# A change to a kernel

A Trainium2 kernel in raw Bass. Each change is traced through the code before it is run; then its result is given, and at the end why.

## The inputs

From the reference program:

~~~python
kernel_name = 'mk_hybrid_d2_jaxref_r8_ca6d5e'
~~~

The reference program's inputs, by name, type and shape:

~~~text
L0_attn_a_X: float32 [16, 256, 128]
L0_attn_a_W_q: float32 [128, 256]
L0_attn_a_W_k: float32 [128, 256]
L0_attn_a_W_v: float32 [128, 256]
L0_attn_a_W_o: float32 [256, 128]
L0_attn_a_lambda_q1: float32 [8, 16]
L0_attn_a_lambda_k1: float32 [8, 16]
L0_attn_a_lambda_q2: float32 [8, 16]
L0_attn_a_lambda_k2: float32 [8, 16]
L0_attn_a_rms_scale: float32 [32]
L0_attn_b_Wq: float32 [128, 128]
L0_attn_b_Wk: float32 [128, 128]
L0_attn_b_Wv: float32 [128, 128]
L0_attn_b_Wo: float32 [128, 128]
L0_ffn_gate_w: float32 [128, 8]
L0_ffn_gate_b: float32 [8]
L0_ffn_sh_w1: float32 [128, 512]
L0_ffn_sh_b1: float32 [512]
L0_ffn_sh_w2: float32 [512, 128]
L0_ffn_sh_b2: float32 [128]
L0_ffn_ew1: float32 [8, 128, 512]
L0_ffn_eb1: float32 [8, 512]
L0_ffn_ew2: float32 [8, 512, 128]
L0_ffn_eb2: float32 [8, 128]
L1_attn_a_Wq: float32 [128, 128]
L1_attn_a_bq: float32 [128]
L1_attn_a_Wk: float32 [128, 128]
L1_attn_a_bk: float32 [128]
L1_attn_a_Wv: float32 [128, 128]
L1_attn_a_bv: float32 [128]
L1_attn_b_gamma1: float32 [128]
L1_attn_b_W_in: float32 [384, 128]
L1_attn_b_conv_w: float32 [192, 1, 4]
L1_attn_b_conv_b: float32 [192]
L1_attn_b_W_gates: float32 [384, 192]
L1_attn_b_b_gates: float32 [384]
L1_attn_b_forget_base: float32 [192]
L1_attn_b_W_out: float32 [128, 192]
L1_attn_b_gamma2: float32 [128]
L1_attn_b_W_grow: float32 [512, 128]
L1_attn_b_W_shrink: float32 [128, 256]
L1_ffn_norm1_w: float32 [128]
L1_ffn_norm2_w: float32 [128]
L1_ffn_wq: float32 [128, 128]
L1_ffn_wk: float32 [128, 128]
L1_ffn_wv: float32 [128, 128]
L1_ffn_wo: float32 [128, 128]
L1_ffn_router_w: float32 [128, 8]
L1_ffn_sh_gate: float32 [128, 256]
L1_ffn_sh_up: float32 [128, 256]
L1_ffn_sh_down: float32 [256, 128]
L1_ffn_e_gate: float32 [8, 128, 256]
L1_ffn_e_up: float32 [8, 128, 256]
L1_ffn_e_down: float32 [8, 256, 128]
~~~

## The kernel

This version passes the check below. Parts that the changes do not touch are left out, as marked.

~~~python
from contextlib import ExitStack
import concourse.bass as bass
from concourse import mybir
F32 = mybir.dt.float32
F32R = mybir.dt.float32r
BF16 = mybir.dt.bfloat16
I32 = mybir.dt.int32
U32 = mybir.dt.uint32
ALU = mybir.AluOpType
ACT = mybir.ActivationFunctionType
AX = mybir.AxisListType.X
P = 128
D = 128
SEQ = 256
NSEQ = 16
TPS = SEQ // P
BLK = 512
TPB = BLK // P
# ... lines 19 to 21 left out
E = 8
NTOK = NSEQ * SEQ
NTT = NTOK // P
# ... lines 25 to 29 left out
EARLY = NBLK - 2
E_CONST = 2.718281828459045
BIG = 1e30
class Chain:
    def __init__(self, eng, sem, base):
        self.eng, self.sem, self.base, self.n = eng, sem, base, 0
    def __call__(self, ins):
        self.n += 1
        ins.then_inc(self.sem, 1)
        self.eng.wait_ge(self.sem, self.base + self.n)
# ... lines 40 to 43 left out
    def sb(self, name, shape, dt=F32):
        return self.ctx.enter_context(self.nc.sbuf_tensor(name, shape, dt))
    def bank(self, name, banks=1):
        return self.ctx.enter_context(self.nc.psum_tensor(name, [P, 512 * banks], F32))
    def sem(self, name):
        s = self.nc.alloc_semaphore(name)
        self.sems.append(s)
        return s
# ... lines 52 to 59 left out
def sparse_constants(nc, ctx, G):
    C = {}
    C["before"] = ctx.enter_context(nc.sbuf_tensor("before", [P, P], BF16))
    C["ones"] = ctx.enter_context(nc.sbuf_tensor("ones", [P, P], BF16))
    C["ids"] = ctx.enter_context(nc.sbuf_tensor("ids", [P, 2, NTT], F32))
    C["rank"] = ctx.enter_context(nc.sbuf_tensor("rank", [P, E], F32))
    C["eidx"] = ctx.enter_context(nc.sbuf_tensor("eidx", [P, E], F32))
    C["ebase"] = ctx.enter_context(nc.sbuf_tensor("ebase", [P, E], F32))
    C["thr"] = ctx.enter_context(nc.sbuf_tensor("thr", [P, CAP // TILE], F32))
    C["kidx"] = ctx.enter_context(nc.sbuf_tensor("kidx", [P, NTAB], F32))
    C["krow"] = ctx.enter_context(nc.sbuf_tensor("krow", [P, NTAB], F32))
    C["slot"] = ctx.enter_context(nc.sbuf_tensor("slot", [P, TILE // P], F32))
    C["e_one"] = ctx.enter_context(nc.sbuf_tensor("e_one", [P, E], F32))
    G["mean"] = ctx.enter_context(nc.sbuf_tensor("mean", [P, NT], F32))
    G["rs"] = ctx.enter_context(nc.sbuf_tensor("rs", [P, NT], F32))
    G["xs"] = [ctx.enter_context(nc.sbuf_tensor(f"xs{c}", [P, NTT, ROWW], F32)) for c in range(2)]
    G["gelu"] = {n: ctx.enter_context(nc.sbuf_tensor(f"gelu_{n}", [P] + s, F32))
                 for n, s in dict(gw=[E], gb=[E], b2=[D], bs1=[4], be1=[E, 4], ws1=[512], ws2=[4, D]).items()}
    G["swiglu"] = {n: ctx.enter_context(nc.sbuf_tensor(f"swiglu_{n}", [P] + s, F32))
                   for n, s in dict(gw=[E], nw=[1], ws1=[512], ws2=[2, D]).items()}
    G["consts_in"] = nc.alloc_semaphore("consts_in")
    G["C"] = C
    G["l2"] = ctx.enter_context(nc.sbuf_tensor("l2", [P, NTT, E], F32))
    G["d2"] = ctx.enter_context(nc.sbuf_tensor("d2", [P, NTT], F32))
    G["dst"] = ctx.enter_context(nc.sbuf_tensor("dst", [P, NTT, 2], U32))
# ... lines 85 to 87 left out
    G["XBUF"] = nc.dram_tensor("xbuf", (E * CAP, ROWW), F32, kind="Internal").ap()
    G["YBUF"] = nc.dram_tensor("ybuf", (2 * NTOK, D), F32, kind="Internal").ap()
class Router:
    def __init__(self, nc, st, tag, G, kind, tiles):
        self.G, self.gelu, self.T, self.K = G, kind == "gelu", tiles, G[kind]
        sb, sem = (lambda n, s, d=F32: st.sb(f"{tag}_{n}", s, d)), (lambda n: st.sem(f"{tag}_{n}"))
        T = tiles
        self.lg, self.o1, self.o2, self.cc, self.qv = [sb(n, [P, T, E]) for n in ("lg", "o1", "o2", "cc", "qv")]
        self.oh, self.prod = sb("oh", [P, T, 2, E]), sb("prod", [P, T, 2, E])
        self.r1, self.r2, self.r3 = [sb(n, [P, T]) for n in ("r1", "r2", "r3")]
        self.Mb, self.Msum, self.dstf = sb("Mb", [P, T, E], BF16), sb("Msum", [P, E]), sb("dstf", [P, T, 2])
        self.m_ready, self.dst_ready, self.route_step = [sem(n) for n in ("route_m", "route_dst", "route_step")]
    def per_tile(self, a):
        return a.unsqueeze(2).to_broadcast([P, self.T, E])
    def per_expert(self, a):
# ... lines 103 to 139 stand in the diff
        pe.matmul(pos, C["before"][:, :], self.Mb[:, :, :], start=True, stop=False)
        for t in range(self.T - 1):
# ... lines 142 to 155 stand in the diff
        out=G["XBUF"][:, :], out_offset=bass.IndirectOffsetOnAxis(ap=G["dst"][:, t, c:c + 1], axis=0),
        in_=G["xs"][c][:, t, :], in_offset=None).then_inc(sent, 16)
def sparse_expert_stage(nc, tag, kind, G, w):
    X, ident, C, XBUF, YBUF = G["X"], G["ident"], G["C"], G["XBUF"], G["YBUF"]
    gelu = kind == "gelu"
# ... lines 161 to 171 left out
    st = Stage(nc)
    sb, sem = (lambda n, s, d=F32: st.sb(f"{tag}_{n}", s, d)), (lambda n: st.sem(f"{tag}_{n}"))
    spare = sb("spare", [P, 1])
    mean, rs = G["mean"], G["rs"]
    xs, K = G["xs"], G[kind]
    gw, ws1, ws2 = K["gw"], K["ws1"], K["ws2"]
# ... lines 178 to 183 left out
    l2, d2 = G["l2"], G["d2"]
# ... lines 185 to 197 left out
    if gelu:
        gb, b2, bs1, be1 = K["gb"], K["b2"], K["bs1"], K["be1"]
# ... lines 200 to 206 left out
    outb, xtb, misc, posb = [st.bank(f"{tag}_{n}") for n in ("out", "xt", "misc", "pos")]
    sh_out, turn_bank = [outb, posb], [xtb, posb, misc, xtb]
    LATE = range(EARLY * TPB, NTT)
    NL = len(LATE)
    lp, pos, tot = misc[:, 0:NL * E], posb[:, 0:NL * E], posb[:, NL * E:NL * E + E]
# ... lines 212 to 214 left out
    sent = w["sent"]
    route = Router(nc, st, tag, G, kind, NL)
# ... lines 217 to 235 left out
    with st.block() as block:
# ... lines 237 to 294 left out
        def _(act):
            act.wait_ge(consts_in, NCONST)
            def turned(b):
# ... lines 298 to 358 left out
        def _(dve):
# ... lines 360 to 374 left out
            def add_base(b, step, n):
                dve.tensor_tensor(XB[:, b + 1, :, :], XB[:, b + 1, :, :], xs[0][:, b * TPB:(b + 1) * TPB, 0:D], ALU.add).then_inc(step, 1)
                dve.wait_ge(step, n + 1)
                dve.tensor_tensor(XB[:, b + 1, :, :], XB[:, b + 1, :, :], b2[:, :].unsqueeze(1).to_broadcast([P, TPB, D]), ALU.add).then_inc(step, 1)
# ... lines 379 to 390 left out
                    add_shared(n - 2)
            norm_late()
# ... lines 393 to 408 stand in the diff
            kb = lambda a: a.unsqueeze(2).to_broadcast([P, NTAB, E])
            eb = lambda a: a.unsqueeze(1).to_broadcast([P, NTAB, E])
# ... lines 411 to 420 left out
            dve.scalar_tensor_tensor(cB[:, :], stE[:, :], -float(TILE), C["ebase"][:, :], ALU.mult, ALU.add)
# ... lines 422 to 515 left out
            for q in range(4):
# ... lines 517 to 523 left out
                part = X[:, PAD + q * 8:PAD + (q + 1) * 8, :]
# ... lines 525 to 529 left out
        def _(pe):
# ... lines 531 to 556 left out
            def places():
                route.prefix(pe, 0, pos)
                for t in range(NL):
                    pe.matmul(tot, C["ones"][:, :], route.Mb[:, t, :], start=t == 0, stop=False)
                pe.matmul(tot, C["ones"][:, :], G["Mrun"][:, :], start=False, stop=True).then_inc(pos_psum, 1)
# ... lines 562 to 635 left out
def make_globals(nc, ctx):
    G = {}
    G["X"] = ctx.enter_context(nc.sbuf_tensor("X", [P, NT, D], F32))
    G["ident"] = ctx.enter_context(nc.sbuf_tensor("ident", [P, P], F32))
    return G
def init_globals(nc, G, x, wg, ws):
    st = Stage(nc)
# ... lines 643 to 645 left out
    X, ident, C = G["X"], G["ident"], G["C"]
    xs, gelu, swiglu, consts_in = G["xs"], G["gelu"], G["swiglu"], G["consts_in"]
# ... lines 648 to 709 left out
def gelu_args(a):
    return {k: a[f"L0_ffn_{k}"] for k in ("gate_w", "gate_b", "sh_w1", "sh_b1", "sh_w2", "sh_b2", "ew1", "eb1", "ew2", "eb2")} | {"eps": 1e-5}
def swiglu_args(a):
    return {"gate_w": a["L1_ffn_router_w"], "norm_w": a["L1_ffn_norm2_w"], "eps": 1e-6} | {k: a["L1_ffn_" + k] for k in ("sh_gate", "sh_up", "sh_down", "e_gate", "e_up", "e_down")}
def attention_stage(nc, tag, kind, G, w):
    X, Y, ident = G["X"], G.get("Y"), G["ident"]
    diff, full, masked = kind == "diff", kind == "full", kind != "full"
    NMAP, QUAD, NQ = 16, 4, 4
# ... lines 718 to 728 left out
    XS = X[:, :, :].rearrange("p (s t) d -> p s t d", t=TPS)
    YS = Y[:, :, :].rearrange("p (s t) d -> p s t d", t=TPS) if full else None
    S0 = PAD // TPS
    st = Stage(nc)
    sb, sem = (lambda n, s, d=F32: st.sb(f"{tag}_{n}", s, d)), (lambda n: st.sem(f"{tag}_{n}"))
# ... lines 734 to 741 left out
    split = not diff
# ... lines 743 to 757 left out
    credit = sb("credit", [P, 16])
    mean_next, rs_next = [G[n][:, :].rearrange("p (s t) -> p s t", t=TPS) for n in ("mean", "rs")]
    stats_next, mv_next, var_next, eps_next = sb("stats_next", [P, TPS, 6]), sb("mv_next", [P, TPS, 2]), sb("var_next", [P, TPS]), sb("eps_next", [P, TPS])
# ... lines 761 to 768 stand in the diff
        ss, sm, sm2, rr = [sb(n, [P, TPS * NV]) for n in ("ss", "sm", "sm2", "rr")]
        lamr = sb("lamr", [P, 4, NV * DH])
# ... lines 771 to 783 left out
    mbank, obank = st.bank(f"{tag}_mt"), st.bank(f"{tag}_ot")
# ... lines 785 to 794 left out
    next_step, mv_next_ready, next_chain, rs_next_ready = sem("next_step"), sem("mv_next_ready"), sem("next_chain"), sem("rs_next_ready")
    RA = 1 if diff else 0
    if split:
        before = ["T", "D", "QK0", "QK1", "QK2", "QK3", "V", "T1", "D1"]
# ... lines 799 to 801 left out
        before = ["T", "QK0", "QK1", "QK2", "QK3", "V", "T1", "QK0n"]
# ... lines 803 to 806 left out
    NP = NSEQ // 2
# ... lines 808 to 812 left out
    def use(i, p, name):
        starts = p == 1 and (not isinstance(i, int) or 1 <= i <= EARLY)
        return offset(i, p) + (routed_order if starts else order).index(name)
    def bank_of(i, p, name):
        starts = p == 1 and (not isinstance(i, int) or 1 <= i <= EARLY)
        return shared[(N0 + p * NM + (routed_order if starts else order).index(name)) % 2]
    lead_bank = {n: shared[k % 2] for k, n in enumerate(before)}
    NEND = offset(NP, 0)
# ... lines 821 to 849 stand in the diff
    with st.block() as block:
        @block.sync
        def _(sp):
# ... lines 853 to 857 left out
            if diff:
                for k, name in enumerate(("lambda_q1", "lambda_q2", "lambda_k1", "lambda_k2")):
                    sp.dma_start(lamr[:, k, :], w[name].rearrange("h d -> (h d)").unsqueeze(0).to_broadcast([P, NV * DH])).then_inc(w_in, 16)
# ... lines 861 to 873 left out
        def _(pool):
# ... lines 875 to 889 left out
            def next_root(b):
# ... lines 891 to 899 left out
                pool.tensor_tensor(rs_next[:, s, :], sq_next[:, :], half[:, 0:TPS], ALU.pow).then_inc(rs_next_ready, 1)
# ... lines 901 to 910 left out
            pool.memset(rows[:, :], 0.0)
# ... lines 912 to 919 stand in the diff
            if diff:
# ... lines 921 to 923 left out
            pool.memset(credit[:, 15:16], 0.0).then_inc(c_pool, 1)
# ... lines 925 to 931 left out
            pool.memset(credit[:, 14:15], 0.0).then_inc(c_pool, 1)
# ... lines 933 to 941 left out
            def causal(n, h, r):
                j = 2 - 2 * h
                pool.wait_ge(t_free, n * 2 + h + 2)
                for k in range(2):
                    keep = Pm[r][:, j + k, :].rearrange("p (c k) -> p c k", k=P)[:, 0::2, :]
                    last = pool.affine_select(out=keep, in_=keep, compare_op=ALU.is_ge, fill=0.0, base=0,
# ... lines 948 to 967 stand in the diff
                for g in range(NQ):
                    n = b * NQ + g
                    if masked:
                        causal(n, 0, g % 2)
                    if diff:
                        if g == 1:
                            root(b + 2)
                        elif g == 2:
# ... lines 976 to 990 stand in the diff
                        causal(n, 1, g % 2)
# ... lines 992 to 998 stand in the diff
                            sends += 1
            if full:
# ... lines 1001 to 1009 left out
            pool.wait_ge(rs_next_ready, NSEQ + 3)
        @block.scalar
        def _(act):
            def take(m, out, in_, **how):
# ... lines 1014 to 1016 left out
                act.activation(out, in_, ACT.Identity, **how).then_inc(misc_read, 1)
            def x_turned(m, misc):
                take(m, xT[:, :], misc[:, 0:SEQ], scale=insc[:, :] if full else 1.0)
            def dense(m, n, misc):
                act.wait_ge(misc_full, m + 1)
                act.activation(high[:, :], misc[:, :], ACT.Identity).then_inc(dense_high, 1)
# ... lines 1023 to 1038 left out
            def products(n):
                act.wait_ge(p_used, n + 2)
                act.activation(OT[:, :], obank[:, 0:NS * SEQ], ACT.Identity).then_inc(ot_read, 1)
            def context(n, g, k):
                act.wait_ge(ob_full, n + 1)
                if g == 0:
                    act.wait_ge(norm_chain, k * NNORM + 3) if diff else act.wait_ge(ctx_ready, k + 1)
# ... lines 1046 to 1064 left out
            else:
                quads(lead["QK0n"], 0, 1, lead_bank["QK0n"])
# ... lines 1067 to 1079 stand in the diff
                for t in range(TPS):
                    last = act.activation(squares_next[:, t, :], YS[:, b + S0 - 2, t, :], ACT.Square, accum_out=ssq_next[:, t:t + 1])
# ... lines 1082 to 1087 left out
            def pair(i, starts, ends):
                for p in range(2):
                    b = i * 2 + p
                    for g in range(NQ):
# ... lines 1092 to 1094 left out
                        if full and g == 0:
                            squares_of_next(b, offset(i, p))
# ... lines 1097 to 1102 stand in the diff
                        if starts and p == 1 and g == 0 and not diff:
                            route_turned(i - 1, 0, use(i, p, "RT0"), bank_of(i, p, "RT0"))
# ... lines 1105 to 1113 left out
                            if starts and p == 1:
                                route_copied(i - 1, 0)
# ... lines 1116 to 1123 stand in the diff
                            if split:
                                dense(use(i, p, "D"), b + 2, bank_of(i, p, "D"))
                            else:
                                quads(use(i, p, "QK0"), 0, p, bank_of(i, p, "QK0"))
                        if ends and p == 0 and g == 0:
                            route_copied(i - 2, 1)
# ... lines 1130 to 1136 stand in the diff
            context(NSEQ * NQ, 3, None)
            ctx_turned(NEND, tail_bank[0])
# ... lines 1139 to 1142 left out
        def _(dve):
            for j, s in enumerate([s_free, t_free, p_used, o_free, mt_read, rs_next_ready] + [p_masked] * masked):
                dve.memset(credit[:, j:j + 1], 0.0).then_inc(s, 1)
# ... lines 1146 to 1154 left out
            def norm(b):
# ... lines 1156 to 1158 left out
                last.then_inc(xhat_ready if full else xn_ready, 1)
            def norm2(b):
                dve.wait_ge(xhat_ready, b + 1)
# ... lines 1162 to 1171 stand in the diff
                dve.wait_ge(dense_high, n + 1)
                dve.wait_ge(misc_read, m)
                dve.tensor_tensor(low[:, :], misc[:, :], high[:, :].bitcast(F32), ALU.subtract).then_inc(misc_read, 1)
# ... lines 1175 to 1192 left out
            else:
                dve.memset(credit[:, 13:14], 0.0).then_inc(started, 1)
# ... lines 1195 to 1207 left out
            if diff:
                dve.wait_ge(started, 1)
                dve.reduce_sum(lams[:, :], lamp[:, :, :].rearrange("p a (h d) -> p (a h) d", d=DH), AX).then_inc(w_step, 1)
# ... lines 1211 to 1251 left out
            def context(k):
# ... lines 1253 to 1256 left out
                else:
                    dve.wait_ge(norm_chain, k + 1)
                    dve.tensor_tensor(ctx[:, :, :].rearrange("p t (h d) -> p t h d", d=DV), O[:, :, :, 0:DV],
                                      rec[:, :, :].unsqueeze(3).to_broadcast([P, TPS, NMAP, DV]), ALU.mult).then_inc(ctx_ready, 1)
            def add_y(k, m, misc):
# ... lines 1262 to 1264 left out
                dst = YS if full else XS
                dve.tensor_tensor(dst[:, k + S0 - 1, :, :], y, dst[:, k + S0 - 1, :, :], ALU.add).then_inc(misc_read, 1)
            def next_stat(b, settled):
# ... lines 1268 to 1273 left out
                dve.wait_ge(rs_next_ready, b + 1)
# ... lines 1275 to 1288 left out
            dve.wait_ge(misc_full, lead["T"] + 1)
# ... lines 1290 to 1296 left out
                            norm2(1)
            if split:
# ... lines 1299 to 1333 stand in the diff
                    for g in range(NQ):
# ... lines 1335 to 1344 stand in the diff
                                top(n + 2, 1, g % 2)
                            for step in steps.get((g, half_), ()):
                                if step is next_stat:
# ... lines 1348 to 1361 stand in the diff
                for step in steps[key]:
                    if step is next_stat:
# ... lines 1364 to 1370 left out
        def _(pe):
# ... lines 1372 to 1380 left out
            def project_dense(m, misc, turned):
                free_bank(m)
                pe.wait_ge(misc_read, turned + 1)
# ... lines 1384 to 1386 left out
            def project(m, k, misc, turned=None):
                free_bank(m)
                if split:
                    if turned is not None:
                        pe.wait_ge(misc_read, turned + 1)
                    part = slice(k % 2 * SEQ, (k % 2 + 1) * SEQ)
# ... lines 1393 to 1470 left out
            def project_out(m, misc, turned):
                free_bank(m)
                pe.wait_ge(misc_read, turned + 1)
# ... lines 1474 to 1500 left out
                project(lead["QK0n"], 0, lead_bank["QK0n"], lead["T1"])
            def route_turn(j, h, m, misc):
# ... lines 1503 to 1514 stand in the diff
                    for g in range(NQ):
                        n = b * NQ + g
                        if g == 0 and (p or not isinstance(i, int) or i):
                            pe.wait_ge(misc_read, (use(i, 0, "QK3") if p else use(i - 1, 1, "QK3")) + 1)
                        elif g == 2:
                            pe.wait_ge(misc_read, use(i, p, "QK1") + 1)
                        scores(n + 2, 0, g, p)
                        if split:
# ... lines 1523 to 1536 stand in the diff
                        if starts and p == 1 and g == RA:
                            route_turn(i - 1, 0, use(i, p, "RT0"), bank_of(i, p, "RT0"))
# ... lines 1539 to 1542 left out
                        elif g == 1:
                            project(use(i, p, "QK2"), 2, bank_of(i, p, "QK2"))
                            values(use(i, p, "V"), bank_of(i, p, "V"))
# ... lines 1546 to 1553 stand in the diff
                        else:
                            if starts and p == 1:
                                route_turn(i - 1, 1, use(i, p, "RT1"), bank_of(i, p, "RT1"))
                            project(use(i, p, "QK0"), 0, bank_of(i, p, "QK0"), use(i, p, "T"))
                            project_out(use(i, p, "y"), bank_of(i, p, "y"), use(i, p, "ctxT"))
# ... lines 1559 to 1565 stand in the diff
            turn_back(NSEQ * NQ)
            turn_ctx(NSEQ, NEND, tail_bank[0])
            project_out(NEND + 1, tail_bank[1], NEND)
    st.close()
def attn_args(kind, a):
    if kind == "diff":
        return {k: a["L0_attn_a_" + n] for k, n in (("wq", "W_q"), ("wk", "W_k"), ("wv", "W_v"), ("wo", "W_o"), ("rms_scale", "rms_scale"),
                                                    ("lambda_q1", "lambda_q1"), ("lambda_k1", "lambda_k1"), ("lambda_q2", "lambda_q2"), ("lambda_k2", "lambda_k2"))}
    if kind == "causal":
        return {k: a["L0_attn_b_" + n] for k, n in (("wq", "Wq"), ("wk", "Wk"), ("wv", "Wv"), ("wo", "Wo"))}
    return {k: a["L1_ffn_" + n] for k, n in (("wq", "wq"), ("wk", "wk"), ("wv", "wv"), ("wo", "wo"), ("norm_w", "norm1_w"))}
def single_head_stage(nc, tag, G, w):
    X, ident = G["X"], G["ident"]
    XS = X[:, :, :].rearrange("p (s t) d -> p s t d", t=TPS)
    S0 = PAD // TPS
    SCALE = float(D) ** -0.5
    st = Stage(nc)
    sb, sem = (lambda n, s, d=F32: st.sb(f"{tag}_{n}", s, d)), (lambda n: st.sem(f"{tag}_{n}"))
# ... lines 1584 to 1599 left out
    with st.block() as block:
# ... lines 1601 to 1621 left out
        def _(act):
            def turned(b):
# ... lines 1624 to 1656 left out
        def _(dve):
            dve.memset(spare[:, :], 0.0).then_inc(x_done, 1)
            def norm(b):
# ... lines 1660 to 1768 left out
    X, Y, ident, GT, VT = G["X"], G["Y"], G["ident"], G["GT"], G["VT"]
# ... lines 1770 to 1773 left out
    st = Stage(nc)
    sb, sem = (lambda n, s, d=F32: st.sb(f"{tag}_{n}", s, d)), (lambda n: st.sem(f"{tag}_{n}"))
    spare, credit = sb("spare", [P, 1]), sb("credit", [P, 2])
    epst = sb("epst", [P, 4])
    stats, mv, half = sb("stats", [P, TPB, 6]), sb("mv", [P, TPB, 2]), sb("half", [P, TPB])
    rs, r2, r3, rq = [sb(n, [P, TPB]) for n in ("rs", "r2", "r3", "rq")]
# ... lines 1780 to 1920 left out
    st = Stage(nc)
    sb, sem = (lambda n, s, d=F32: st.sb(f"{tag}_{n}", s, d)), (lambda n: st.sem(f"{tag}_{n}"))
# ... lines 1923 to 1928 left out
    credit = sb("credit", [HC, 8])
    gb = [st.bank(f"{tag}_g{k}") for k in range(4)]
# ... lines 1931 to 2039 left out
def gated_mlp_stage(nc, tag, G, w):
    X, Y, ident = G["X"], G.get("Y"), G["ident"]
    XB = X[:, :, :].rearrange("p (b t) d -> p b t d", t=TPB)
    YB = Y[:, :, :].rearrange("p (b t) d -> p b t d", t=TPB)
    st = Stage(nc)
    sb, sem = (lambda n, s, d=F32: st.sb(f"{tag}_{n}", s, d)), (lambda n: st.sem(f"{tag}_{n}"))
    spare, credit = sb("spare", [P, 1]), sb("credit", [P, 2])
    stats, mv, half = sb("stats", [P, TPB, 6]), sb("mv", [P, TPB, 2]), sb("half", [P, TPB])
    rs, r2, r3 = [sb(n, [P, TPB]) for n in ("rs", "r2", "r3")]
# ... lines 2049 to 2055 left out
    with st.block() as block:
# ... lines 2057 to 2084 left out
        def _(dve):
# ... lines 2086 to 2094 left out
            def norm(b):
# ... lines 2096 to 2184 left out
def network(nc, a, out):
    Stage.closed = []
    with ExitStack() as ctx:
        G = make_globals(nc, ctx)
        sparse_constants(nc, ctx, G)
        sent = [nc.alloc_semaphore(f"sent{k}") for k in range(4)]
        init_globals(nc, G, a["L0_attn_a_X"].rearrange("b s d -> (b s) d"), gelu_args(a), swiglu_args(a))
# ... lines 2192 to 2205 stand in the diff
           "L1_attn_b_W_in", "L1_attn_b_W_gates", "L1_attn_b_W_out", "L1_attn_b_W_grow", "L1_attn_b_W_shrink")
def kernel(**inputs):
# ... lines 2208 to 2222 left out
~~~

## The check

Each version is built for the chip and then run in the instruction-level simulator with its race detector on. The run must end, and the outputs must be finite and agree with the reference within bounds. A version can fail by a data race, a semaphore race, a deadlock, NaN or inf, wrong values, a read of memory that it has not written, or a refusal by the build. The simulator fills memory that was never written with NaN and refuses most reads of bytes that still belong to an earlier tile.

## Change 1, to the kernel above

~~~diff
--- before.py
+++ after.py
@@ -103,37 +103,54 @@
         return a.unsqueeze(1).to_broadcast([P, self.T, E])
     def seen(self, a):
         return a.rearrange("p (t e) -> p t e", e=E)
+    def at(self, dve, n, k):
+        dve.wait_ge(self.route_step, n * 16 + k)
     def read_logits(self, dve, n, lp):
-        ch = Chain(dve, self.route_step, n * 16)
         if self.gelu:
-            ch(dve.tensor_tensor(self.lg[:, :, :], self.seen(lp), self.per_expert(self.K["gb"][:, :]), ALU.add))
+            dve.tensor_tensor(self.lg[:, :, :], self.seen(lp), self.per_expert(self.K["gb"][:, :]), ALU.add).then_inc(self.route_step, 1)
         else:
-            ch(dve.tensor_copy(self.lg[:, :, :], self.seen(lp)))
-    def choose_first(self, dve, n, l2):
-        ch = Chain(dve, self.route_step, n * 16 + 1)
-        ch(dve.reduce_max(self.r1[:, :], self.lg[:, :, :], AX))
+            dve.tensor_copy(self.lg[:, :, :], self.seen(lp)).then_inc(self.route_step, 1)
+    def first_max(self, dve, n):
+        self.at(dve, n, 1)
+        dve.reduce_max(self.r1[:, :], self.lg[:, :, :], AX).then_inc(self.route_step, 1)
+    def first_gaps(self, dve, n, l2):
+        self.at(dve, n, 2)
         dve.tensor_tensor(l2, self.lg[:, :, :], self.per_tile(self.r1[:, :]), ALU.subtract)
-        ch(dve.tensor_tensor(self.cc[:, :, :], self.lg[:, :, :], self.per_tile(self.r1[:, :]), ALU.is_equal))
-    def choose_second(self, dve, n):
-        ch = Chain(dve, self.route_step, n * 16 + 3)
-        ch(dve.tensor_tensor(self.o1[:, :, :], self.cc[:, :, :], self.per_expert(self.G["C"]["rank"][:, :]), ALU.mult))
-        ch(dve.reduce_max(self.r2[:, :], self.o1[:, :, :], AX))
-        ch(dve.tensor_tensor(self.oh[:, :, 0, :], self.o1[:, :, :], self.per_tile(self.r2[:, :]), ALU.is_equal))
-        ch(dve.scalar_tensor_tensor(self.o2[:, :, :], self.oh[:, :, 0, :], -3e38, self.lg[:, :, :], ALU.mult, ALU.add))
-    def choose_third(self, dve, n, d2):
-        ch = Chain(dve, self.route_step, n * 16 + 7)
-        ch(dve.reduce_max(self.r3[:, :], self.o2[:, :, :], AX))
+        dve.tensor_tensor(self.cc[:, :, :], self.lg[:, :, :], self.per_tile(self.r1[:, :]), ALU.is_equal).then_inc(self.route_step, 1)
+    def first_ranks(self, dve, n):
+        self.at(dve, n, 3)
+        dve.tensor_tensor(self.o1[:, :, :], self.cc[:, :, :], self.per_expert(self.G["C"]["rank"][:, :]), ALU.mult).then_inc(self.route_step, 1)
+    def first_lowest(self, dve, n):
+        self.at(dve, n, 4)
+        dve.reduce_max(self.r2[:, :], self.o1[:, :, :], AX).then_inc(self.route_step, 1)
+    def first_choice(self, dve, n):
+        self.at(dve, n, 5)
+        dve.tensor_tensor(self.oh[:, :, 0, :], self.o1[:, :, :], self.per_tile(self.r2[:, :]), ALU.is_equal).then_inc(self.route_step, 1)
+    def others(self, dve, n):
+        self.at(dve, n, 6)
+        dve.scalar_tensor_tensor(self.o2[:, :, :], self.oh[:, :, 0, :], -3e38, self.lg[:, :, :], ALU.mult, ALU.add).then_inc(self.route_step, 1)
+    def second_max(self, dve, n):
+        self.at(dve, n, 7)
+        dve.reduce_max(self.r3[:, :], self.o2[:, :, :], AX).then_inc(self.route_step, 1)
+    def second_gaps(self, dve, n, d2):
+        self.at(dve, n, 8)
         dve.tensor_tensor(d2, self.r3[:, :], self.r1[:, :], ALU.subtract)
-        ch(dve.tensor_tensor(self.cc[:, :, :], self.o2[:, :, :], self.per_tile(self.r3[:, :]), ALU.is_equal))
-        ch(dve.tensor_tensor(self.o1[:, :, :], self.cc[:, :, :], self.per_expert(self.G["C"]["rank"][:, :]), ALU.mult))
-    def choose_fourth(self, dve, n, counted):
-        ch = Chain(dve, self.route_step, n * 16 + 10)
-        ch(dve.reduce_max(self.r2[:, :], self.o1[:, :, :], AX))
-        ch(dve.tensor_tensor(self.oh[:, :, 1, :], self.o1[:, :, :], self.per_tile(self.r2[:, :]), ALU.is_equal))
+        dve.tensor_tensor(self.cc[:, :, :], self.o2[:, :, :], self.per_tile(self.r3[:, :]), ALU.is_equal).then_inc(self.route_step, 1)
+    def second_ranks(self, dve, n):
+        self.at(dve, n, 9)
+        dve.tensor_tensor(self.o1[:, :, :], self.cc[:, :, :], self.per_expert(self.G["C"]["rank"][:, :]), ALU.mult).then_inc(self.route_step, 1)
+    def second_lowest(self, dve, n):
+        self.at(dve, n, 10)
+        dve.reduce_max(self.r2[:, :], self.o1[:, :, :], AX).then_inc(self.route_step, 1)
+    def second_choice(self, dve, n):
+        self.at(dve, n, 11)
+        dve.tensor_tensor(self.oh[:, :, 1, :], self.o1[:, :, :], self.per_tile(self.r2[:, :]), ALU.is_equal).then_inc(self.route_step, 1)
+    def chosen(self, dve, n):
+        self.at(dve, n, 12)
         dve.tensor_tensor(self.Mb[:, :, :], self.oh[:, :, 0, :], self.oh[:, :, 1, :], ALU.add).then_inc(self.m_ready, 1)
+    def counted(self, dve, n):
         dve.wait_ge(self.m_ready, n + 1)
-        if counted:
-            ch(dve.reduce_sum(self.Msum[:, :], self.Mb[:, :, :].rearrange("p t e -> p e t"), AX))
+        dve.reduce_sum(self.Msum[:, :], self.Mb[:, :, :].rearrange("p t e -> p e t"), AX).then_inc(self.route_step, 1)
     def prefix(self, pe, n, out):
         C, Mrun, pos = self.G["C"], self.G["Mrun"], self.seen(out)
         pe.wait_ge(self.m_ready, n + 1)
@@ -142,14 +159,17 @@
             pe.matmul(pos[:, t + 1:self.T, :], C["ones"][:, :], self.Mb[:, t:t + 1, :].to_broadcast([P, self.T - 1 - t, E]), start=False, stop=False, skip_group_check=True)
         return pe.matmul(pos, C["ones"][:, :], Mrun[:, :].unsqueeze(1).to_broadcast([P, self.T, E]), start=False, stop=True)
     def read_places(self, dve, n, out):
-        ch = Chain(dve, self.route_step, n * 16 + 13)
-        ch(dve.tensor_tensor(self.qv[:, :, :], self.seen(out), self.per_expert(self.G["C"]["ebase"][:, :]), ALU.add))
-    def place(self, dve, n, dst, counted):
-        ch = Chain(dve, self.route_step, n * 16 + 14)
-        ch(dve.tensor_tensor(self.prod[:, :, :, :], self.oh[:, :, :, :], self.qv[:, :, :].unsqueeze(2).to_broadcast([P, self.T, 2, E]), ALU.mult))
+        dve.tensor_tensor(self.qv[:, :, :], self.seen(out), self.per_expert(self.G["C"]["ebase"][:, :]), ALU.add).then_inc(self.route_step, 1)
+    def taken(self, dve, n, counted):
+        self.at(dve, n, 14)
+        dve.tensor_tensor(self.prod[:, :, :, :], self.oh[:, :, :, :], self.qv[:, :, :].unsqueeze(2).to_broadcast([P, self.T, 2, E]), ALU.mult).then_inc(self.route_step, 1)
         if counted:
             dve.tensor_tensor(self.G["Mrun"][:, :], self.G["Mrun"][:, :], self.Msum[:, :], ALU.add)
-        ch(dve.reduce_sum(self.dstf[:, :, :], self.prod[:, :, :, :], AX))
+    def places(self, dve, n):
+        self.at(dve, n, 15)
+        dve.reduce_sum(self.dstf[:, :, :], self.prod[:, :, :, :], AX).then_inc(self.route_step, 1)
+    def place(self, dve, n, dst):
+        self.at(dve, n, 16)
         dve.tensor_copy(dst, self.dstf[:, :, :]).then_inc(self.dst_ready, 1)
 def send_rows(pool, G, t, c, sent):
     pool.indirect_dma_start(
@@ -393,16 +413,26 @@
             dve.wait_ge(consts_in, NCONST)
             dve.wait_ge(lg_psum, 1)
             route.read_logits(dve, 0, lp)
-            route.choose_first(dve, 0, l2[:, LATE.start:NTT, :])
-            route.choose_second(dve, 0)
-            route.choose_third(dve, 0, d2[:, LATE.start:NTT])
-            route.choose_fourth(dve, 0, False)
+            route.first_max(dve, 0)
+            route.first_gaps(dve, 0, l2[:, LATE.start:NTT, :])
+            route.first_ranks(dve, 0)
+            route.first_lowest(dve, 0)
+            route.first_choice(dve, 0)
+            route.others(dve, 0)
+            route.second_max(dve, 0)
+            route.second_gaps(dve, 0, d2[:, LATE.start:NTT])
+            route.second_ranks(dve, 0)
+            route.second_lowest(dve, 0)
+            route.second_choice(dve, 0)
+            route.chosen(dve, 0)
             dve.memset(spare[:, :], 0.0).then_inc(route.route_step, 1)
             shared_part(0)
             dve.wait_ge(pos_psum, 1)
             route.read_places(dve, 0, pos)
             dve.tensor_copy(nE[:, :], tot).then_inc(tab_step, 1)
-            route.place(dve, 0, G["dst"][:, LATE.start:NTT, :], False)
+            route.taken(dve, 0, False)
+            route.places(dve, 0)
+            route.place(dve, 0, G["dst"][:, LATE.start:NTT, :])
             shared_part(1)
             shared_part(2)
             ch = Chain(dve, tab_step, 0)
@@ -761,8 +791,6 @@
     sq_next = sb("sq_next", [P, TPS])
     if full:
         squares_next, ssq_next, inv_d = sb("squares_next", [P, TPS, D]), sb("ssq_next", [P, TPS]), sb("inv_d", [P, TPS])
-    if full:
-        nil_rows = sb("nil_rows", [P, TPS, D])
     if diff:
         T2 = sb("T2", [P, TPS, NMAP, DV])
         Dd = sb("Dd", [P, TPS, NV, DV])
@@ -821,29 +849,34 @@
     assert NM % 2 == NMR % 2
     tail_bank = [shared[NEND % 2], shared[(NEND + 1) % 2]]
     dense_high = sem("dense_high")
-    RSLOT = {(0, 0, 0): ("first",)}
+    BATCH = 1 if diff else 2
     if diff:
-        RSLOT |= {(0, 0, 1): ("second",), (0, 3, 0): ("third",), (0, 3, 1): ("fourth",), (1, 0, 0): ("place",), (1, 0, 1): ("norm0",), (1, 3, 0): ("norm1",)}
+        RSLOT = {(0, 0, 0): ("first_max", "first_gaps"), (0, 0, 1): ("first_ranks", "first_lowest", "first_choice", "others"),
+                 (0, 3, 0): ("second_max", "second_gaps", "second_ranks"), (0, 3, 1): ("second_lowest", "second_choice", "chosen", "counted"),
+                 (1, 0, 0): ("taken", "places", "place")}
         PLACE = (1, 0)
     else:
-        RSLOT |= {(0, 1, 1): ("second",), (0, 2, 0): ("third",), (0, 2, 1): ("fourth",), (0, 3, 0): ("place",), (0, 3, 1): ("norm0",), (1, 2, 0): ("norm1",)}
-        PLACE = (0, 3)
-    FIRST_SEND = 5 if diff else 4
+        RSLOT = {(0, 0, 0): ("first_max",), (0, 0, 1): ("first_gaps", "first_ranks"), (0, 2, 0): ("first_lowest", "first_choice"), (0, 3, 0): ("others", "second_max"),
+                 (1, 0, 0): ("second_gaps",), (1, 0, 1): ("second_ranks", "second_lowest", "second_choice"), (1, 1, 0): ("chosen",),
+                 (1, 2, 0): ("counted", "taken"), (1, 3, 0): ("places", "place")}
+        PLACE = (1, 2)
+    FIRST_SEND = 4 * NQ + 5 if diff else 8 * NQ + 1
     SENDS = (1, 1, 2, 0) if full else (1, 0, 2, 1)
     sent, R = w["sent"], w["next"]
     RSRC = X if R == "gelu" else Y
     RXS = [a[:, :, :].rearrange("p (s t) c -> p s t c", t=TPS) for a in G["xs"]]
-    RL2 = G["l2"][:, :, :].rearrange("p (b t) e -> p b t e", t=TPB)
-    RD2 = G["d2"][:, :].rearrange("p (b t) -> p b t", t=TPB)
-    RDST = G["dst"][:, :, :].rearrange("p (b t) c -> p b t c", t=TPB)
+    RL2 = G["l2"][:, :, :].rearrange("p (b t) e -> p b t e", t=BATCH * TPB)
+    RD2 = G["d2"][:, :].rearrange("p (b t) -> p b t", t=BATCH * TPB)
+    RDST = G["dst"][:, :, :].rearrange("p (b t) c -> p b t c", t=BATCH * TPB)
     RSRCS = RSRC[:, :, :].rearrange("p (s t) d -> p s t d", t=TPS)
-    route = Router(nc, st, tag, G, R, TPB)
-    rxn, rxT = [sb(f"rxn{k}", [P, TPS, D]) for k in range(2)], sb("rxT", [P, BLK])
-    rlp = mbank[:, SEQ:SEQ + TPB * E]
+    route = Router(nc, st, tag, G, R, BATCH * TPB)
+    rxT = sb("rxT", [P, BLK])
+    rlp, rpos = mbank[:, SEQ:SEQ + BATCH * TPB * E], mbank[:, SEQ + P:SEQ + P + BATCH * TPB * E]
+    routed = lambda i, ends: ends and (i - 2) % BATCH == BATCH - 1
     if "clear" in w:
         zero, zero_set = sb("zero", [P, 16 * ROWW]), sem("zero_set")
         CLEARS = E * CAP // P // 16
-    rxn_ready, rcopy_ready, rfirst_ready = sem("rxn_ready"), sem("rcopy_ready"), sem("rfirst_ready")
+    rxn_ready, rcopy_ready = sem("rxn_ready"), sem("rcopy_ready")
     NROOT = 5 if full else 1
     NNORM = 5 if diff else 1
     NWIN = 16 * (4 + (4 + P // DV if diff else 0) + (1 if full else 0))
@@ -912,8 +945,6 @@
             pool.memset(nil[:, :], 0.0)
             if full:
                 pool.memset(inv_d[:, :], 1.0 / D)
-            if full:
-                pool.memset(nil_rows[:, :, :], 0.0)
             pool.memset(eps_next[:, :], 1e-6 if full else 1e-5)
             pool.memset(inv_dv[:, :], 1.0 / DV)
             pool.memset(eps_dv[:, :], 1e-5)
@@ -948,20 +979,23 @@
                                               pattern=[[0, 2], [1, P]], channel_multiplier=-1)
                 last.then_inc(p_masked, 1)
             def send(n):
-                j, k = n // (2 * TPB), n % (2 * TPB)
+                j = n // (2 * TPB * BATCH)
                 pool.wait_ge(route.dst_ready, j + 1)
-                pool.wait_ge(rcopy_ready, 2 * j + 4)
-                if full:
-                    pool.wait_ge(rfirst_ready, 2 * j + 4)
-                send_rows(pool, G, j * TPB + k // 2, k % 2, sent)
+                pool.wait_ge(rcopy_ready, 2 * BATCH * (j + 1))
+                send_rows(pool, G, n // 2, n % 2, sent)
             if split:
                 root(2)
             def add_context(b):
                 pool.wait_ge(misc_read, use(b // 2, b % 2, "y") + 1)
                 pool.tensor_tensor(XS[:, b + S0 - 1, :, :], XS[:, b + S0 - 1, :, :], YS[:, b + S0 - 1, :, :], ALU.add)
-            def first_copy(q):
-                pool.wait_ge(rxn_ready, q + 1)
-                pool.tensor_tensor(RXS[0][:, q, :, 0:D], rxn[q % 2][:, :, :], nil_rows[:, :, :], ALU.add).then_inc(rfirst_ready, 1)
+            def route_norm(q):
+                pool.wait_ge(rs_next_ready, q + 4)
+                for t in range(TPS):
+                    if route.gelu:
+                        last = pool.tensor_scalar(RXS[0][:, q, t, 0:D], RSRCS[:, q + S0, t, :], mean_next[:, q + S0, t:t + 1], rs_next[:, q + S0, t:t + 1], ALU.subtract, ALU.mult)
+                    else:
+                        last = pool.tensor_scalar(RXS[0][:, q, t, 0:D], RSRCS[:, q + S0, t, :], rs_next[:, q + S0, t:t + 1], None, ALU.mult)
+                last.then_inc(rxn_ready, 1)
             sends = 0
             pause = CLEARS if "clear" in w else 0
             for b in range(NSEQ):
@@ -976,15 +1010,15 @@
                             head_root(b)
                     else:
                         for k in range(SENDS[g]):
-                            if n >= 4 * NQ + FIRST_SEND and sends < EARLY * 2 * TPB:
+                            if n >= FIRST_SEND and sends < EARLY * 2 * TPB:
                                 send(sends)
                                 sends += 1
                         if g == 0 and full and b > 0:
                             add_context(b - 1)
-                            if 3 <= b < EARLY * TPB // TPS + 3:
-                                first_copy(b - 3)
                         elif g == 1:
                             next_root(b)
+                            if 2 <= b < EARLY * TPB // TPS + 2:
+                                route_norm(b - 2)
                         elif g == 3 and b + 3 < NSEQ + 2:
                             root(b + 3)
                     if masked:
@@ -992,7 +1026,9 @@
                     if diff:
                         if g == 0:
                             next_root(b)
-                        if n >= 4 * NQ + FIRST_SEND and sends < EARLY * 2 * TPB:
+                            if 2 <= b < EARLY * TPB // TPS + 2:
+                                route_norm(b - 2)
+                        if n >= FIRST_SEND and sends < EARLY * 2 * TPB:
                             if pause and sends == 0:
                                 pool.wait_ge(G["rows_zero"], 16 * pause)
                             send(sends)
@@ -1067,13 +1103,10 @@
             def route_turned(j, h, m, misc):
                 act.wait_ge(misc_full, m + 1)
                 act.wait_ge(misc_read, m)
-                if h == 0:
-                    act.wait_ge(route.route_step, j * 16)
                 act.activation(rxT[:, h * SEQ:(h + 1) * SEQ], misc[:, 0:SEQ], ACT.Identity, scale=1.0 if route.gelu else route.K["nw"][:, :]).then_inc(misc_read, 1)
             def route_copied(j, h):
-                for c in range(1 if full else 0, 2):
-                    last = act.activation(RXS[c][:, 2 * j + h, :, 0:D], rxn[h][:, :, :], ACT.Identity)
-                last.then_inc(rcopy_ready, 1)
+                act.wait_ge(rxn_ready, 2 * j + h + 1)
+                act.activation(RXS[1][:, 2 * j + h, :, 0:D], RXS[0][:, 2 * j + h, :, 0:D], ACT.Identity).then_inc(rcopy_ready, 1)
             def squares_of_next(b, settled):
                 act.wait_ge(misc_read, settled)
                 act.wait_ge(rs_next_ready, b + 1)
@@ -1097,6 +1130,8 @@
                         elif full and g == 2:
                             second_norm(b + 2)
                         if g == 3:
+                            if starts and p == 1 and split:
+                                route_turned(i - 1, 1, use(i, p, "RT1"), bank_of(i, p, "RT1"))
                             ctx_turned(use(i, p, "ctxT"), bank_of(i, p, "ctxT"))
                         exp(n, 1, g % 2)
                         context(n, (g + 3) % NQ, b)
@@ -1116,8 +1151,6 @@
                         elif g == 2:
                             quads(use(i, p, "QK3"), 3, 1 - p, bank_of(i, p, "QK3"))
                             x_turned(use(i, p, "T"), bank_of(i, p, "T"))
-                            if starts and p == 1 and split:
-                                route_turned(i - 1, 1, use(i, p, "RT1"), bank_of(i, p, "RT1"))
                         else:
                             if starts and p == 1 and not split:
                                 route_turned(i - 1, 1, use(i, p, "RT1"), bank_of(i, p, "RT1"))
@@ -1130,7 +1163,7 @@
             pair(0, False, False)
             act.wait_ge(G["consts_in"], G["consts"])
             pair(1, True, False)
-            with act.Fori(2, NP - 1) as i:
+            for i in range(2, NP - 1):
                 pair(i, True, True)
             pair(NP - 1, False, True)
             products(NSEQ * NQ)
@@ -1162,10 +1195,6 @@
                 for t in range(TPS):
                     last = dve.tensor_scalar(xn[:, t, :], YS[:, b + S0, t, :], rs3[:, t:t + 1], None, ALU.mult)
                 last.then_inc(xn_ready, 1)
-            for h in range(2):
-                dve.memset(credit[:, 11 + h:12 + h], 0.0).then_inc(rcopy_ready, 1)
-                if full:
-                    dve.memset(credit[:, 9 + h:10 + h], 0.0).then_inc(rfirst_ready, 1)
             dve.memset(G["Mrun"][:, :], 0.0)
             stat(0)
             def dense_low(m, n, misc):
@@ -1299,35 +1328,40 @@
                 dense_low(lead["D1"], 1, lead_bank["D1"])
                 stat(2)
             with_max(0, 0, 0)
-            def route_norm(j, h, b):
-                dve.wait_ge(rs_next_ready, b + 2)
-                dve.wait_ge(rcopy_ready, 2 * j + h + 1)
-                if full:
-                    dve.wait_ge(rfirst_ready, 2 * j + h + 1)
-                sq = 2 * j + h
-                for t in range(TPS):
-                    if route.gelu:
-                        last = dve.tensor_scalar(rxn[h][:, t, :], RSRCS[:, sq + S0, t, :], mean_next[:, sq + S0, t:t + 1], rs_next[:, sq + S0, t:t + 1], ALU.subtract, ALU.mult)
+            def route_part(key, n):
+                for part in RSLOT.get(key, ()):
+                    if part == "first_max":
+                        route.first_max(dve, n)
+                    elif part == "first_gaps":
+                        route.first_gaps(dve, n, RL2[:, n, :, :])
+                    elif part == "first_ranks":
+                        route.first_ranks(dve, n)
+                    elif part == "first_lowest":
+                        route.first_lowest(dve, n)
+                    elif part == "first_choice":
+                        route.first_choice(dve, n)
+                    elif part == "others":
+                        route.others(dve, n)
+                    elif part == "second_max":
+                        route.second_max(dve, n)
+                    elif part == "second_gaps":
+                        route.second_gaps(dve, n, RD2[:, n, :])
+                    elif part == "second_ranks":
+                        route.second_ranks(dve, n)
+                    elif part == "second_lowest":
+                        route.second_lowest(dve, n)
+                    elif part == "second_choice":
+                        route.second_choice(dve, n)
+                    elif part == "chosen":
+                        route.chosen(dve, n)
+                    elif part == "counted":
+                        route.counted(dve, n)
+                    elif part == "taken":
+                        route.taken(dve, n, True)
+                    elif part == "places":
+                        route.places(dve, n)
                     else:
-                        last = dve.tensor_scalar(rxn[h][:, t, :], RSRCS[:, sq + S0, t, :], rs_next[:, sq + S0, t:t + 1], None, ALU.mult)
-                last.then_inc(rxn_ready, 1)
-            def route_part(key, i, starts, ends):
-                for part in RSLOT.get(key, ()):
-                    if part.startswith("norm"):
-                        if starts:
-                            h = int(part[4])
-                            route_norm(i - 1, h, i * 2 + h)
-                    elif ends:
-                        if part == "first":
-                            route.choose_first(dve, i - 2, RL2[:, i - 2, :, :])
-                        elif part == "second":
-                            route.choose_second(dve, i - 2)
-                        elif part == "third":
-                            route.choose_third(dve, i - 2, RD2[:, i - 2, :])
-                        elif part == "fourth":
-                            route.choose_fourth(dve, i - 2, True)
-                        else:
-                            route.place(dve, i - 2, RDST[:, i - 2, :, :], True)
+                        route.place(dve, n, RDST[:, n, :, :])
             def pair(i, starts, ends):
                 for p in range(2):
                     b = i * 2 + p
@@ -1335,10 +1369,10 @@
                         n = b * NQ + g
                         top(n + 2, 0, g % 2)
                         read = None
-                        if ends and (p, g) == (0, 0):
-                            read = lambda: route.read_logits(dve, i - 2, rlp)
-                        elif ends and (p, g) == PLACE:
-                            read = lambda: route.read_places(dve, i - 2, rlp)
+                        if routed(i, ends) and (p, g) == (0, 0):
+                            read = lambda: route.read_logits(dve, (i - 2) // BATCH, rlp)
+                        elif routed(i, ends) and (p, g) == PLACE:
+                            read = lambda: route.read_places(dve, (i - 2) // BATCH, rpos)
                         with_max(n + 1, (g + 1) % NQ, p if g < NQ - 1 else 1 - p, read)
                         for half_ in range(2):
                             if half_:
@@ -1348,14 +1382,15 @@
                                     step(b, offset(i, p))
                                 elif step is not stat or not isinstance(b, int) or b + ahead[stat] < NSEQ + 2:
                                     step(b + ahead.get(step, 0))
-                            route_part((p, g, half_), i, starts, ends)
+                            if routed(i, ends):
+                                route_part((p, g, half_), (i - 2) // BATCH)
                     add_y(b, use(i, p, "y"), bank_of(i, p, "y"))
                     if split:
                         dense_low(use(i, p, "D"), b + 2, bank_of(i, p, "D"))
             pair(0, False, False)
             dve.wait_ge(G["consts_in"], G["consts"])
             pair(1, True, False)
-            with dve.Fori(2, NP - 1) as i:
+            for i in range(2, NP - 1):
                 pair(i, True, True)
             pair(NP - 1, False, True)
             for key in sorted(steps):
@@ -1503,12 +1538,13 @@
                 free_bank(m)
                 pe.wait_ge(rxn_ready, 2 * j + h + 1)
                 for t in range(TPS):
-                    last = pe.transpose(misc[:, t * P:(t + 1) * P], rxn[h][:, t, :], ident[:, :])
+                    last = pe.transpose(misc[:, t * P:(t + 1) * P], RXS[0][:, 2 * j + h, t, 0:D], ident[:, :])
                 last.then_inc(misc_full, 1)
-            def route_logits(turned):
+            def route_logits(j, turned):
                 pe.wait_ge(misc_read, turned + 1)
                 for t in range(TPB):
-                    pe.matmul(rlp[:, t * E:(t + 1) * E], rxT[:, t * P:(t + 1) * P], route.K["gw"][:, :], start=True, stop=True)
+                    k = j % BATCH * TPB + t
+                    pe.matmul(rlp[:, k * E:(k + 1) * E], rxT[:, t * P:(t + 1) * P], route.K["gw"][:, :], start=True, stop=True)
             def pair(i, starts, ends):
                 for p in range(2):
                     b = i * 2 + p
@@ -1523,14 +1559,16 @@
                             weigh(n, (g - 1) % NQ, p if g else 1 - p)
                         if ends and (p, g) == (0, 0):
                             pe.wait_ge(mt_read, n + 2)
-                            route_logits(use(i - 1, 1, "RT1"))
-                        elif ends and (p, g) == PLACE:
+                            route_logits(i - 2, use(i - 1, 1, "RT1"))
+                        elif routed(i, ends) and (p, g) == PLACE:
                             pe.wait_ge(mt_read, n + 2)
-                            route.prefix(pe, i - 2, rlp)
+                            route.prefix(pe, (i - 2) // BATCH, rpos)
                         turn_max(n + 1, (g + 1) % 2)
                         if not split:
                             weigh(n, (g - 1) % NQ, p if g else 1 - p)
                         if g == 3:
+                            if starts and p == 1 and split:
+                                route_turn(i - 1, 1, use(i, p, "RT1"), bank_of(i, p, "RT1"))
                             turn_ctx(b, use(i, p, "ctxT"), bank_of(i, p, "ctxT"))
                         scores(n + 2, 1, g, p)
                         turn_back(n)
@@ -1546,8 +1584,6 @@
                         elif g == 2:
                             project(use(i, p, "QK3"), 3, bank_of(i, p, "QK3"))
                             turn(b + 2, use(i, p, "T"), bank_of(i, p, "T"))
-                            if starts and p == 1 and split:
-                                route_turn(i - 1, 1, use(i, p, "RT1"), bank_of(i, p, "RT1"))
                         elif split:
                             project_out(use(i, p, "y"), bank_of(i, p, "y"), use(i, p, "ctxT"))
                             project_dense(use(i, p, "D"), bank_of(i, p, "D"), use(i, p, "T"))
@@ -1559,7 +1595,7 @@
             pair(0, False, False)
             pe.wait_ge(G["consts_in"], G["consts"])
             pair(1, True, False)
-            with pe.Fori(2, NP - 1) as i:
+            for i in range(2, NP - 1):
                 pair(i, True, True)
             pair(NP - 1, False, True)
             weigh(NSEQ * NQ, 3, 1)
@@ -2192,14 +2228,14 @@
         attention_stage(nc, "A1", "diff", G, attn_args("diff", a) | {"next": "gelu", "sent": sent[0], "left": 5, "clear": True})
         G["Y"] = ctx.enter_context(nc.sbuf_tensor("Y", [P, NT, D], F32))
         sparse_expert_stage(nc, "F1", "gelu", G, gelu_args(a) | {"pads": True, "sent": sent[0], "left": 5})
-        attention_stage(nc, "A2", "causal", G, attn_args("causal", a) | {"next": "gelu", "sent": sent[1], "left": 4})
-        sparse_expert_stage(nc, "F2", "gelu", G, gelu_args(a) | {"sent": sent[1], "left": 4})
+        attention_stage(nc, "A2", "causal", G, attn_args("causal", a) | {"next": "gelu", "sent": sent[1], "left": 17})
+        sparse_expert_stage(nc, "F2", "gelu", G, gelu_args(a) | {"sent": sent[1], "left": 17})
         single_head_stage(nc, "A3", G, {k: a["L1_attn_a_" + k] for k in ("Wq", "bq", "Wk", "bk", "Wv", "bv")})
-        attention_stage(nc, "A4", "full", G, attn_args("full", a) | {"next": "swiglu", "sent": sent[2], "left": 4})
-        sparse_expert_stage(nc, "F3", "swiglu", G, swiglu_args(a) | {"sent": sent[2], "left": 4})
+        attention_stage(nc, "A4", "full", G, attn_args("full", a) | {"next": "swiglu", "sent": sent[2], "left": 17})
+        sparse_expert_stage(nc, "F3", "swiglu", G, swiglu_args(a) | {"sent": sent[2], "left": 17})
         recurrence_layer(nc, G, a)
-        attention_stage(nc, "A5", "full", G, attn_args("full", a) | {"next": "swiglu", "sent": sent[3], "left": 4})
-        sparse_expert_stage(nc, "F4", "swiglu", G, swiglu_args(a) | {"sent": sent[3], "left": 4, "out": out.rearrange("b s d -> (b s) d")})
+        attention_stage(nc, "A5", "full", G, attn_args("full", a) | {"next": "swiglu", "sent": sent[3], "left": 17})
+        sparse_expert_stage(nc, "F4", "swiglu", G, swiglu_args(a) | {"sent": sent[3], "left": 17, "out": out.rearrange("b s d -> (b s) d")})
         nc.clear_and_free_semaphores(Stage.closed)
         nc.all_engine_barrier()
 _TURNED = ("L0_attn_b_Wq", "L0_attn_b_Wk", "L0_attn_b_Wv", "L0_attn_b_Wo", "L1_attn_a_Wq", "L1_attn_a_Wk", "L1_attn_a_Wv",
~~~

### Trace

1. The hunks in diff order.
 - Router: `Chain` calls become `.then_inc(self.route_step, 1)` plus `at(n, k)` waits. The methods are split.
 - F stage: the same calls unrolled, with the `memset(spare)` increment kept.
 - Attention allocations: `nil_rows`, `rxn`, `rfirst_ready` go. `BATCH`, `rpos`, `routed` arrive, `RSLOT`, `PLACE`, `FIRST_SEND` change, and views with `t=BATCH * TPB` arrive.
 - Pool: `nil_rows` memset and `first_copy` go, `send` has new counts, and `route_norm(q)` writes `RXS[0]`.
 - ACT: the `route_step` wait goes, `route_copied` copies `RXS[0]` to `RXS[1]`, split RT1 moves from g=2 to g=3, and `Fori` becomes `range`.
 - DVE: credits and `route_norm` go, `route_part` is rewritten, `Fori` becomes `range`.
 - PE: transposes read `RXS[0]`, `route_logits` takes `j`, RT1 moves, `Fori` becomes `range`.
 - `left` changes from 4 to 17 for A2, A4, A5 and their F stages.

2. Does a round still make 16 increments of `route_step`? read_logits 1, first_max 2, first_gaps 3, first_ranks 4, first_lowest 5, first_choice 6, others 7, second_max 8, second_gaps 9, second_ranks 10, second_lowest 11, second_choice 12, counted 13, read_places 14, taken 15, places 16. Each `at` names the predecessor: `others` waits 6, `chosen` 12, `place` 16. In the F stage the memset supplies 13 and `taken` waits 14. The total holds.

3. Non-diff order: `read_places` sits in `with_max` at (1,2), before the slot (1,2,0) `("counted", "taken")`. So read_places brings 13 and counted 14. `taken` needs both `qv` and `Msum`, and `at(14)` counts both. `counted` first waits `m_ready` n+1. In diff, `counted` is in (0,3,1), before the (1,0) read. Either order is covered by 14.

4. Reuse of scratch: `cc` is rewritten by `second_gaps` after `at(8)`, past first_ranks (4). `o1` is rewritten after 9, past first_choice (6). `r2` at `at(10)` follows its use by 6. The unsignalled `l2` and `d2` writes precede signalled writes on VectorE, whose queue the Trainium skill (PSUM page) calls strict FIFO; they feed no wait inside the round.

5. Batching by hand, with six early j (EARLY=6, NP=8). Non-diff: i=2 gives j=0, k=0..3, not routed. i=3 gives j=1, k=4..7, routed with n=0. i=5 gives n=1; i=7 gives j=5, n=2. `RL2` with t=8 has four rows, and rows 0..2 cover tiles 0..23; LATE begins at 24. Diff: `% 1 == 0` routes every i from 2 to 7, n=0..5.

6. PSUM: `rlp` is columns 256..319 and `rpos` 384..447 of a 512-column bank. Could a `start=True` transpose or logits matmul in between destroy the first half of the logits? The Trainium skill (PSUM) says such a matmul clears bits, not data, and each logits product is a single matmul. The prefix group is issued contiguously on PE, so no other start breaks its accumulation. Writes into the bank are behind `pe.wait_ge(mt_read, n + 2)`. `read_logits` no longer waits inside `with_max`; its read and the `mt_read` increment are on the same in-order DVE, and the left-out body already had to place the read before that increment.

7. Prefix deadlock? PE at (1,2) waits `m_ready` n+1; DVE issues `chosen` at (1,1,0), before its `with_max` at (1,2). In diff `chosen` is at (0,3,1) and PE waits at (1,0). No cycle. `Mrun` is added after `read_places`, hence after the prefix that reads it.

8. `route_norm(b-2)` waits `rs_next_ready >= q + 4 = b + 2`: one credit plus `next_root(0..b)`. It stands directly behind `next_root(b)`. The old DVE version used sequence q=b-2 with wait b+2 too, so rs, and the statistics behind it, are for the same sequence. Who writes `mean_next` is left out; the root for a sequence follows its statistics. Is the source X or Y final? ACT squares read `YS[b + S0 - 2]` after `misc_read`, and `add_y(b-1)` writes that sequence; the root follows. Range 2..13 gives q=0..11, all twelve. GpSimd touches only SBUF, with per-partition fp32 scalars.

9. `rxn_ready`: PE waits 2j+h+1. RT0 in b=2i+1 needs q=b-3, done last sequence. RT1 needs q=b-2, written by Pool at g=0 (diff) or g=1, and used at g=3. ACT copies wait the same count. Every writer of `RXS[0]` precedes its readers; each q has its own region, so dropping the `rxn` reuse credits loses nothing.

10. The removed ACT wait `route_step, j * 16` guarded `rxT`. At i=2, PE issues `route_logits(0)` at (0,0), then RT0 of j=1 at p=1. ACT writes `rxT` after `misc_full, m + 1`, incremented by that later transpose. The skill's TensorE page says MATMULs complete in program order, so the old reads are over. Closed.

11. The moved RT1: bank order T, RT1, ctxT is unchanged on PE and ACT. Both place it immediately before ctxT at g=3. PE needs the QK3 read for RT1 and the T read for ctxT, which ACT makes at g=2. No cross wait appears.

12. Sends, non-diff: the first is at n=33 (b=8, g=1) in A4 and A5, and at n=34 (b=8, g=2) in A2. Batch 0's `place` is in i=3, b=7, g=3, n=31. b=8 sends 3, b=9..15 send 28, total 31; 48-31=17, matching `left`. Index 16 falls in b=12 and needs `dst_ready` 2, given at n=47. Index 32 is never reached. `rcopy_ready` 4 and 8 come from copies up to (1,1) and (3,1), at b=6 and b=10. Diff: 43 sends from n=21, left 5, place at n=20. `n // 2, n % 2` equals the old index. The handling of `left` in F is left out; the value 5 is also odd.

13. Unrolling: does integer i give other offsets? Pool's `add_context` already calls `use(b // 2, ...)` with integers 0..7, and `starts` holds for 1..6, matching `pair(i, True, ...)`. `b` up to 13 keeps the stat guard true for small leads. The `read` lambdas are used in the same trip.

14. Space: Router doubles by about 1.3 KiB, while `rxn` (2 KiB) and `nil_rows` (1 KiB, full) go. Growth is negative. Removed credits match new counts starting from 0.

15. Forecast: no fault found. The riskiest new access is ACT's `rxT` write without the `route_step` wait, closed by `act.wait_ge(misc_full, m + 1)` on a transpose issued after the logits matmuls. Residual doubt is the unseen `mean_next` writer and the F stage's `left` code.

Verdict before the run: it passes the check (chance of passing: 84 in 100).

### Result

The version passed the check. It also gave the right result on a Trainium2 chip.

## Why change 1 passed

A near version deadlocked:

~~~text
DeadlockException: Deadlock detected!
simulate(): machine quiescent with 16 timeline(s) still parked — deadlock:
  core 0 I-50693: parked on SemWait { wait: SyncWait { sync_type: semaphore, id: 105, ant_name: Some("sent3"), wait_mode: sem_ge_imm, wait_value: Some(1024), wait_reg: None }, receive_overhead_ns: 0 }
  core 0 I-51916: parked on SemWait { wait: SyncWait { sync_type: semaphore, id: 183, ant_name: Some("F4_y_ready"), wait_mode: sem_ge_imm, wait_value: Some(1), wait_reg: None }, receive_overhead_ns: 8 }
[cut]
~~~

From that version to this one:

~~~diff
--- before.py
+++ after.py
@@ -2236,5 +2236,5 @@
         recurrence_layer(nc, G, a)
         attention_stage(nc, "A5", "full", G, attn_args("full", a) | {"next": "swiglu", "sent": sent[3], "left": 17})
-        sparse_expert_stage(nc, "F4", "swiglu", G, swiglu_args(a) | {"sent": sent[3], "left": 4, "out": out.rearrange("b s d -> (b s) d")})
+        sparse_expert_stage(nc, "F4", "swiglu", G, swiglu_args(a) | {"sent": sent[3], "left": 17, "out": out.rearrange("b s d -> (b s) d")})
         nc.clear_and_free_semaphores(Stage.closed)
         nc.all_engine_barrier()
~~~

The easiest place to break is the split of row sends between an attention stage and its expert stage. In A5 `send` now starts at `FIRST_SEND = 8 * NQ + 1`, n = 33. With `SENDS = (1, 1, 2, 0)`, b = 8 issues 3 and b = 9 to 15 issue 28, so 31 of the 48 early sends. The expert stage owes 17 more, plus 16 for the eight tiles of `LATE`. That is 64 sends, and `.then_inc(sent, 16)` gives 64 × 16 = 1024.

The line that keeps this right is `sparse_expert_stage(nc, "F4", ... "left": 17 ...)`. The near version kept 4 there: 31 + 4 + 16 = 51 sends, so `sent3` would stop at 816. Its message shows I-50693 parked on `sent3` with `wait_value: Some(1024)`; the wait on `F4_y_ready` likely follows from it. The code that uses `left` is not printed, so 816 is a count, not a logged value.

The rule comes from the code and the message: the increments issued by both stages must reach the waited total. F2 and F3 carry 17 as well, matching A2 and A4, whose 31 sends follow from the same `FIRST_SEND`. A1 starts at n = 21, sends 43, and leaves 5.

The trace in hindsight. Step 12 decided it: 31 sends, "48-31=17, matching `left`", and index 16 behind `dst_ready` 2 recount correctly. Step 12 left open how F uses `left`; the near run ties a short F4 value to the 1024 wait. Step 15 ranked the `rxT` write as riskiest, while the near run shows the send count as a place where one literal stops the kernel. Step 6 rested on the unseen body of `with_max`, step 8 on the unseen writer of `mean_next`, and step 11 on the bank order, whose full lists are not printed. The pass, in the simulator and on the chip, brought no fault from these, without showing the lines.

To carry over. When a change delays the first send of a loop shared between two stages, recount the sends each stage issues and compare the sum times 16 with the waited total, checking the leftover constant at both call sites of every pair.
